# A change to a kernel

A Trainium2 kernel in raw Bass. Each change is traced through the code before it is run; then its result is given, and at the end why.

## The inputs

From the reference program:

~~~python
kernel_name = 'mk_adaln_attn_ffn_d4_seqx_r8_b33b12'
~~~

The reference program's inputs, by name, type and shape:

~~~text
x: float32 [4, 256, 256]
fside_BxSxS_0: float32 [4, 256, 256]
cond_512: float32 [4, 64]
L0_cond_w: float32 [256]
L0_cond_u: float32 [256]
L0_attn_qkv_w: float32 [768, 256]
L0_attn_qkv_norm_w: float32 [256]
L0_attn_proj_w: float32 [256, 256]
L0_attn_proj_norm_w: float32 [256]
L0_attn_norm_w: float32 [256]
L0_attn_s: float32 [16]
L0_cond2_w: float32 [256]
L0_cond2_u: float32 [256]
L0_ffn_router_w: float32 [8, 256]
L0_ffn_w_gate_up: float32 [8, 256, 1024]
L0_ffn_w_down: float32 [8, 512, 256]
L0_ffn_shared_gate_up: float32 [256, 1024]
L0_ffn_shared_down: float32 [512, 256]
L1_cond_w: float32 [256]
L1_cond_u: float32 [256]
L1_attn_global_tokens: float32 [1, 16, 256]
L1_attn_ln_scale: float32 [256]
L1_attn_ln_bias: float32 [256]
L1_attn_Wq: float32 [256, 256]
L1_attn_Wk: float32 [256, 256]
L1_attn_Wv: float32 [256, 256]
L1_attn_Wo: float32 [256, 256]
L1_cond2_w: float32 [256]
L1_cond2_u: float32 [256]
L1_ffn_Wg: float32 [8, 256]
L1_ffn_W1: float32 [896, 256]
L1_ffn_W2: float32 [256, 896]
L1_ffn_W3: float32 [896, 256]
L1_ffn_A1: float32 [8, 32, 256]
L1_ffn_B1: float32 [8, 896, 32]
L1_ffn_A2: float32 [8, 32, 896]
L1_ffn_B2: float32 [8, 256, 32]
L1_ffn_A3: float32 [8, 32, 256]
L1_ffn_B3: float32 [8, 896, 32]
L2_cond_w: float32 [256]
L2_cond_u: float32 [256]
L2_attn_w_qkv: float32 [5120, 256]
L2_attn_w_o: float32 [256, 2048]
L2_attn_q_norm_w: float32 [128]
L2_attn_q_norm_b: float32 [128]
L2_attn_k_norm_w: float32 [128]
L2_attn_k_norm_b: float32 [128]
L2_cond2_w: float32 [256]
L2_cond2_u: float32 [256]
L2_ffn_w_gate_up: float32 [1408, 256]
L2_ffn_w_down: float32 [256, 704]
L3_cond_w: float32 [256]
L3_cond_u: float32 [256]
L3_attn_norm_w: float32 [256]
L3_attn_W_skip: float32 [512, 256]
L3_attn_W_in: float32 [512, 256]
L3_attn_conv_w: float32 [512, 1, 4]
L3_attn_conv_b: float32 [512]
L3_attn_Wd1: float32 [128, 512]
L3_attn_Wd2: float32 [512, 128]
L3_attn_bd2: float32 [512]
L3_attn_WB: float32 [16, 512]
L3_attn_WC: float32 [16, 512]
L3_attn_A_log: float32 [512, 16]
L3_attn_W_D: float32 [512]
L3_attn_W_out: float32 [256, 512]
L3_cond2_w: float32 [256]
L3_cond2_u: float32 [256]
L3_ffn_rg_w: float32 [16, 256]
L3_ffn_ru_w: float32 [16, 256]
L3_ffn_extra_scale: float32 [16]
L3_ffn_extra_bias: float32 [16]
L3_ffn_Wg: float32 [16, 176, 256]
L3_ffn_Wu: float32 [16, 176, 256]
L3_ffn_Wd: float32 [16, 256, 176]
L3_ffn_Sg: float32 [352, 256]
L3_ffn_Su: float32 [352, 256]
L3_ffn_Sd: float32 [256, 352]
~~~

## The kernel

This version passes the check below. Parts that the changes do not touch are left out, as marked.

~~~python
import concourse.bass as bass
from concourse import mybir
F32 = mybir.dt.float32
BF16 = mybir.dt.bfloat16
F32R = mybir.dt.float32r
U32 = mybir.dt.uint32
ALU = mybir.AluOpType
ACT = mybir.ActivationFunctionType
AX = mybir.AxisListType.X
P = 128
C = 256
CT = C // P
NB, T = 4, 256
TOK = NB * T
TT = TOK // P
HALF = 512
NH = TOK // HALF
NCOND = 8
ROUND = 1.5 * 2.0 ** 23
# ... lines 20 to 25 stand in the diff
    return slice(i * n, (i + 1) * n)
def flat(a):
    return a.rearrange("p a b -> p (a b)")
class Steps:
    def __init__(self, nc, name):
        self.sem, self.n = nc.alloc_semaphore(name), 0
    def tick(self):
        self.n += 1
        return self.n
class Signal:
    def __init__(self, sem, base=0):
        self.sem, self.base, self.total = sem, base, base
    def up(self, n=1):
        self.total += n
        return self.sem
    def at(self, n):
        return self.sem, self.base + n
class Kernel:
    def __init__(self, nc, d, out):
        self.nc, self.d, self.out = nc, d, out
        self.base = (nc.sbuf_base + 63) // 64 * 64
        self.signals, self.spare, self.kept = {}, [], set()
        self.v_steps, self.a_steps = Steps(nc, "vector_steps"), Steps(nc, "scalar_steps")
        self.fences = nc.alloc_semaphore("stage_fence")
        self.pairs = [nc.alloc_psum_tensor(f"bank{i}", [P, 2, 512], F32) for i in range(4)]
        self.banks = [self.pairs[i // 2][:, i % 2, :] for i in range(8)]
        b = self.buf
        self.XT, self.XC = b("residual", [P, CT, TOK]), b("conditioned", [P, CT, TOK])
        self.ident, self.identb = b("ident", [P, P]), b("identb", [P, P], BF16)
        self.ones = b("ones", [P, P])
        self.vecs = b("vecs", [P, d["vecs"].shape[1]])
        self.eps = b("eps", [P, 4])
        self.tf, self.gain = b("tf", [P, NB]), b("gain", [P, NB])
        self.decay = b("decay", [P, NCOND, CT, NB])
        self.factor_at = [self.base + i * 4 * CT * TOK for i in range(3)]
        self.factors = [b(f"factor{i}", [P, CT, TOK]) for i in range(3)]
        self.low = self.base
        self.kv, self.kvg = b("side", [P, CT, TOK]), b("side_gain", [P, CT, TOK])
        self.ek, self.ekv = b("ek", [P, CT, TOK]), b("ekv", [P, CT, TOK])
        first = self.base
        self.m_cond = b("cond", [P, NB, d["cond"].shape[1]])
        self.at(first)
        self.euk_at = self.base
        self.euk = b("wkv_euk", [P, TOK])
        self.nf, self.df = b("wkv_nf", [P, TOK]), b("wkv_df", [P, TOK])
        self.backward_at = self.base
# ... lines 72 to 77 stand in the diff
            size *= n
        a = self.nc.alloc_sbuf_tensor_at(name, shape, dt, offset=self.base)
        self.base += (size + 31) // 32 * 32
        return a
    def at(self, base):
        self.base = base
    def __getitem__(self, name):
        if name not in self.signals:
            self.signals[name] = Signal(*self.spare.pop(0)) if self.spare else Signal(self.nc.alloc_semaphore(name))
        return self.signals[name]
    def software(self, *names):
        for name in names:
            self.signals[name] = Signal(self.nc.alloc_semaphore(name))
            self.kept.add(name)
    def retire(self, *prefixes):
        for name in [n for n in self.signals if n.startswith(prefixes) and n not in self.kept]:
            old = self.signals.pop(name)
            self.spare.append((old.sem, old.total))
    def vcol(self, name, n=0):
        at = self.d["vec_offsets"][name] + n
        return self.vecs[:, at:at + 1]
    def eps_col(self, v):
        return self.eps[:, EPS[v]:EPS[v] + 1]
    def v_tick(self):
        return self.v_steps.tick()
    def a_tick(self):
        return self.a_steps.tick()
def arrive(k, e):
    e.drain().then_inc(k.fences, 1)
def leave(k, e, n):
    e.wait_ge(k.fences, 4 * n)
def mm(e, out, pairs, start=True, stop=True):
    last = None
    for n, (lhs, rhs) in enumerate(pairs):
        last = e.matmul(out, lhs, rhs, start=start and n == 0, stop=stop and n == len(pairs) - 1, skip_group_check=True)
    return last
# ... lines 114 to 122 stand in the diff
        e.tensor_scalar(k.euk[:, :], k.kv[:, ct, :], k.vcol("cond_u", l * CT + ct), 30.0, ALU.add, ALU.min).then_inc(k["wkv_exponent"].up(), 1)
        yield
        for b in range(NB):
            dec = k.decay[:, l, ct, b:b + 1]
            now, later = slice(b * T, (b + 1) * T), slice(b * T + 1, (b + 1) * T)
            for x, before, behind in ((k.ekv, k.nf, nb), (k.ek, k.df, db)):
                xs = x[:, ct, now]
                e.tensor_tensor_scan(before[:, later], xs[:, 0:T - 1], dec.to_broadcast([P, T - 1]), 0.0, ALU.add, ALU.mult).then_inc(k.v_steps.sem, 1)
                k.v_tick()
                yield
                e.tensor_tensor_scan(behind[:, now][:, ::-1], dec.to_broadcast([P, T]), xs[:, ::-1], 0.0, ALU.mult, ALU.add).then_inc(k.v_steps.sem, 1)
                scanned = k.v_tick()
                yield
            if b == 1 and at:
                wkv_finish(k, e, jobs[at - 1])
                yield
        e.wait_ge(k.v_steps.sem, scanned)
        e.tensor_tensor(nb[:, :], nb[:, :], k.nf[:, :], ALU.add).then_inc(k.v_steps.sem, 1)
        num = k.v_tick()
        yield
        e.tensor_tensor(db[:, :], db[:, :], k.df[:, :], ALU.add).then_inc(k.v_steps.sem, 1)
        den = k.v_tick()
        yield
        e.wait_ge(*k["wkv_euk"].at(j + 1))
        e.wait_ge(k.v_steps.sem, den)
        e.tensor_tensor(db[:, :], db[:, :], k.euk[:, :], ALU.add).then_inc(k.v_steps.sem, 1)
        den = k.v_tick()
        yield
        e.tensor_tensor(k.euk[:, :], k.euk[:, :], k.kvg[:, ct, :], ALU.mult).then_inc(k.v_steps.sem, 1)
        own = k.v_tick()
        yield
        e.wait_ge(k.v_steps.sem, den)
        e.tensor_scalar(db[:, :], db[:, :], 1e-8, None, ALU.max).then_inc(k["wkv_den"].up(), 1)
        yield
        e.wait_ge(k.v_steps.sem, own)
        e.tensor_tensor(nb[:, :], nb[:, :], k.euk[:, :], ALU.add).then_inc(k["wkv_num"].up(), 1)
        yield
        if not at:
            yield
    wkv_finish(k, e, jobs[-1])
# ... lines 163 to 175 stand in the diff
        for _ in range(WKV_STEPS - 1):
            yield
        e.wait_ge(*k["wkv_den"].at(j + 1))
        e.activation(db[:, :], db[:, :], ACT.Ln).then_inc(k.a_steps.sem, 1)
        e.wait_ge(k.a_steps.sem, k.a_tick())
        e.activation(db[:, :], db[:, :], ACT.Exp, scale=-1.0).then_inc(k["wkv_inverse"].up(), 1)
        yield
def step(background, n):
    for _ in range(n):
        next(background, None)
def run_out(background):
    for _ in background:
        pass
def condition_scalar(k, e, l):
    for h in range(NH):
        if l:
            e.wait_ge(*k["residual"].at(2 * l + h - 1))
        else:
# ... lines 194 to 200 stand in the diff
def conditioned(k, e, l, h):
    e.wait_ge(*k["conditioned"].at(2 * l + h + 1))
NORM_TILES = (2, 4, 4, 2, 2)
def norm_scalar(k, e, n, src, sq, rs, eps, first, each):
    signal, before = first
    for h in range(NH):
        e.wait_ge(*signal.at(before + each * (h + 1)))
        e.activation(sq[:, :, half(h)], src[:, :, half(h)], ACT.Square).then_inc(k["squares"].up(), 1)
    for h in range(NH):
        e.wait_ge(*k["square_sums"].at(2 * n + h + 1))
        e.activation(rs[:, half(h)], k.banks[6 + h][:, :], ACT.Ln, scale=1.0 / C, bias=k.eps_col(eps)).then_inc(k.a_steps.sem, 1)
        e.wait_ge(k.a_steps.sem, k.a_tick())
        e.activation(rs[:, half(h)], rs[:, half(h)], ACT.Exp, scale=-0.5).then_inc(k["inverse_root"].up(), 1)
def norm_tensor(k, e, n, sq):
    for h in range(NH):
        e.wait_ge(*k["squares"].at(2 * n + h + 1))
        mm(e, k.banks[6 + h][:, :], [(k.ones[:, :], sq[:, ct, half(h)]) for ct in range(NORM_TILES[n])]).then_inc(k["square_sums"].up(), 1)
def norm_vector(k, e, n, src, rs, wname, dst):
    for h in range(NH):
        e.wait_ge(*k["inverse_root"].at(2 * n + h + 1))
        for ct in range(NORM_TILES[n]):
            last = e.scalar_tensor_tensor(dst[:, ct, half(h)], src[:, ct, half(h)], k.vcol(wname, ct), rs[:, half(h)], ALU.mult, ALU.mult)
        last.then_inc(k["normed"].up(), 1)
def add_residual(k, e, h, ct, bank):
    o = k.XT[:, ct, half(h)]
    added = e.tensor_tensor(o, o, bank[:, :], ALU.add)
    if ct == CT - 1:
        added.then_inc(k["residual"].up(), 1)
def start_sync(k, e):
    d = k.d
    e.dma_start(k.vecs[:, :], d["vecs"]).then_inc(k["load_side"].up(16), 16)
# ... lines 232 to 235 left out
def start_vector(k, e):
# ... lines 237 to 243 left out
    for ct in range(CT):
# ... lines 245 to 262 left out
    for ct in range(CT):
# ... lines 264 to 267 left out
    run_out(wkv_vector(k, e, [(0, 0), (0, 1)]))
# ... lines 269 to 276 left out
    for ct in range(CT):
        e.wait_ge(*k["side_capped"].at(ct + 1))
        e.activation(k.ek[:, ct, :], k.ek[:, ct, :], ACT.Exp).then_inc(k["side_exp"].up(), 1)
class Linear:
    PAIRS = [(b, t, jj) for b in range(NB) for t in range(4) for jj in range(2)]
    NPR = 3
    def __init__(self, k):
# ... lines 284 to 288 left out
        self.q4, self.k4 = b("l0_q4", [P, 4, TOK]), b("l0_k4", [P, 4, TOK])
        self.v = b("l0_v", [P, TT, 2 * C])
        self.partq, self.partp = b("l0_partq", [P, 2]), b("l0_partp", [P, 2])
        self.rs = b("l0_rs", [P, TOK])
        low = k.base
        self.sq = b("l0_sq", [P, CT, TOK])
# ... lines 295 to 322 left out
def linear_vector(k, e):
# ... lines 324 to 338 left out
    background = wkv_vector(k, e, [(1, 0), (1, 1)])
    e.wait_ge(*k["l0_masks"].at(32))
    for n, (b, t, jj) in enumerate(m.PAIRS):
# ... lines 342 to 346 left out
        step(background, 2)
    run_out(background)
# ... lines 349 to 352 left out
        for ct in range(CT):
# ... lines 354 to 363 left out
def linear_scalar(k, e):
    m = k.linear
    e.wait_ge(*k["constants"].at(5))
    first = wkv_scalar(k, e, [(0, 0), (0, 1)])
    step(first, 1)
# ... lines 369 to 371 left out
    run_out(first)
    condition_scalar(k, e, 0)
    norm_scalar(k, e, 0, k.XC, m.sq, m.rs, 2.0 ** -23, (k["conditioned"], 0), 1)
# ... lines 375 to 378 left out
    background = wkv_scalar(k, e, [(1, 0), (1, 1)])
    for n, (b, t, jj) in enumerate(m.PAIRS):
# ... lines 381 to 384 left out
        step(background, 2)
# ... lines 386 to 388 left out
    run_out(background)
    norm_scalar(k, e, 1, m.q4, m.k4, m.rs, 1e-6, (k["l0_out"], 0), 8)
    norm_scalar(k, e, 2, m.q4, m.k4, m.rs, 2.0 ** -23, (k["normed"], 2), 1)
def linear_tensor(k, e):
    m, banks = k.linear, k.banks
    e.wait_ge(*k["constants"].at(5))
    for n, part in enumerate((m.partq, m.partp)):
# ... lines 396 to 444 left out
        for ct in range(CT):
            mm(e, banks[2 * h + ct][:, :], [(m.wp[:, n, tile(ct)], m.q4[:, n, half(h)]) for n in range(4)]).then_inc(k["l0_projected"].up(), 1)
def token_logits_tensor(k, e, l, w, n, done):
    for tt in range(TT):
        if tt % 4 == 0:
            conditioned(k, e, l, tt // 4)
# ... lines 451 to 483 left out
class Top1:
    E, F = 8, 512
    FT = F // P
    BLOCKS = TOK // P + E - 1
    NG, ND, NX = 3, 4, 3
    def __init__(self, k):
# ... lines 490 to 492 left out
        self.sorted = k.nc.dram_tensor("m0_sorted", [self.BLOCKS * P, C], F32).ap()
        self.results = k.nc.dram_tensor("m0_results", [self.BLOCKS * P, C], F32).ap()
# ... lines 495 to 588 left out
def top1_vector(k, e):
# ... lines 590 to 599 left out
    background = wkv_vector(k, e, [(2, 0), (2, 1), (3, 0), (3, 1)])
    for n in range(4):
        top1_shared_product(k, e, n)
        step(background, 2)
    top1_shared_add(k, e, 0)
    for s in range(m.BLOCKS):
# ... lines 606 to 608 left out
        step(background, 6)
    for n in range(4, 8):
        top1_shared_product(k, e, n)
        step(background, 2)
    top1_shared_add(k, e, 1)
    run_out(background)
# ... lines 615 to 625 left out
def top1_scalar(k, e):
# ... lines 627 to 633 left out
    background = wkv_scalar(k, e, [(2, 0), (2, 1), (3, 0), (3, 1)])
    for n in range(4):
        top1_shared_silu(k, e, n)
        step(background, 2)
# ... lines 638 to 643 left out
    for s in range(m.BLOCKS + 2):
# ... lines 645 to 664 left out
        if s < m.BLOCKS:
            step(background, 6)
    for n in range(4, 8):
        top1_shared_silu(k, e, n)
        step(background, 2)
    run_out(background)
# ... lines 671 to 680 left out
        at = bass.IndirectOffsetOnAxis(ap=m.row_at[:, s:s + 1], axis=0)
# ... lines 682 to 769 left out
class Banded:
# ... lines 771 to 776 left out
    def __init__(self, k):
        k.at(k.factor_at[2])
        b = k.buf
        self.xn = b("b_xn", [P, CT, TOK])
# ... lines 781 to 785 left out
        self.o4 = b("b_o4", [P, 4, TOK])
# ... lines 787 to 793 left out
        self.vw = b("b_vw", [P, TOK // 32, C])
        low = k.base
        self.rs = b("b_rs", [P, TOK])
# ... lines 797 to 801 left out
        self.rows = k.nc.dram_tensor("b_values", [NB, 3 * self.Q + T, C], F32).ap()
# ... lines 803 to 808 left out
def banded_sync(k, e):
# ... lines 810 to 819 left out
    for i in range(2):
        e.dma_start(m.vw[64 * i + 48:64 * i + 64, :, :], m.vg[:, :].unsqueeze(1).to_broadcast([m.NG, TOK // 32, C])).then_inc(k["load_b_vg"].up(16), 16)
# ... lines 822 to 953 left out
def banded_pool(k, e):
# ... lines 955 to 963 left out
    for h in range(NH):
        conditioned(k, e, 2, h)
# ... lines 966 to 970 left out
def banded_tensor(k, e):
    m, banks = k.banded, k.banks
    for h in range(NH):
        conditioned(k, e, 2, h)
# ... lines 975 to 1023 left out
            for i in range(4):
                last = e.transpose(banks[2][:, tile(i)], flat(m.s[o % m.NS][:, 2 * i:2 * i + 2, :]), k.ident[:, :])
            last.then_inc(k["b_turned"].up(), 1)
        if n < m.GROUPS:
            _, hh, g = banded_place(n)
            e.wait_ge(*(k["b_first_blocks"].at(n + 1) if n < 4 else k["b_blocks"].at(n - 3)))
            e.wait_ge(*k["b_keys"].at(3 * (n // 4) + 3))
            if n >= 2:
                e.wait_ge(*k["b_shifted"].at(n - 1))
            e.wait_ge(*k["b_mask_ready"].at(2))
            e.matmul(banks[n % 2][:, :], m.hot[:, :], m.msk[:, n % 2, :], start=True, stop=False, skip_group_check=True)
            for w in range(8):
                at = 2 * (w % 4) + w // 4
                last = e.matmul(banks[n % 2][:, tile(at, m.KEYS)], m.qb[hh][:, 8 * g + w, :], m.kw[hh][:, 8 * g + w, :], start=False, stop=True, skip_group_check=True)
            last.then_inc(k["b_scores"].up(), 1)
        if o >= 0:
            h, hh, g = banded_place(o)
            out = k.pairs[2 + o % 2]
            e.wait_ge(*k["b_turned_out"].at(o + 1))
            e.wait_ge(*k["load_b_vg"].at(32))
            e.wait_ge(*k[f"load_b_v{2 * h + g // 2}"].at(192))
            if o < 2:
                e.wait_ge(*k["b_queries"].at(1))
                e.wait_ge(*k["b_keys"].at(6))
            else:
                e.wait_ge(*k["b_out"].at(4 * (o - 2) + 4))
            for w in range(8):
                i, j = w % 2, w // 2
                rows = slice(64 * i, 64 * i + 64)
                last = e.matmul(out[:, i, tile(j)], m.vw[rows, 16 * h + 4 * g + j, tile(hh)], m.pt[o % 2][rows, j, :], start=True, stop=True, skip_group_check=True)
            last.then_inc(k["b_mixed"].up(), 1)
# ... lines 1055 to 1060 stand in the diff
    def __init__(self, k):
        k.at(k.high)
        b, E, F, FT = k.buf, self.E, self.F, self.FT
        self.wr = b("r_wr", [P, CT, E])
        self.w1, self.w3, self.w2 = b("r_w1", [P, CT, F]), b("r_w3", [P, CT, F]), b("r_w2", [P, FT, C])
        self.b1, self.b3, self.a2, self.b2 = b("r_b1", [P, CT, F]), b("r_b3", [P, CT, F]), b("r_a2", [P, FT, C]), b("r_b2", [P, CT, C])
        self.rows = b("r_rows", [18, TOK])
        self.a1, self.a3 = b("r_a1", [P, CT, C]), b("r_a3", [P, CT, C])
        self.sel, self.selx = b("r_sel", [18, 2, P]), b("r_selx", [18, 2, CT, P])
        low = k.base
        self.revi, self.pr = b("r_revi", [P, TT, E]), b("r_pr", [P, TT, E])
        self.hot, self.tmp = b("r_hot", [P, TT, 18]), b("r_tmp", [P, 2, TT, 16])
        self.st = b("r_st", [P, 4, TT])
        k.at(low)
        after = k.base
        k.at(k.factor_at[2])
        self.maskx = b("r_maskx", [P, 2, CT, HALF])
        k.at(after)
        self.rwb = b("r_rwb", [P, 2, HALF])
        self.am = [[b(f"r_am{i}{j}", [P, CT, HALF]) for j in range(2)] for i in range(2)]
        self.ys = b("r_ys", [P, FT, HALF])
        self.y = [[b(f"r_y{i}{j}", [P, HALF]) for j in range(3)] for i in range(2)]
        self.sl = [b(f"r_sl{i}", [P, HALF]) for i in range(2)]
        self.md, self.u2, self.u3 = self.sl, self.am[0][0], [self.am[0][1][:, c, :] for c in range(CT)]
    def order(self):
        out = []
        for ft in range(self.FT + 1):
            if ft < self.FT:
                out.append((ft, 0))
            if ft > 0:
                out.append((ft - 1, 1))
        return out
def lora_sync(k, e):
    m, d = k.lora, k.d
    e.dma_start(m.wr[:, :, :], d["r_router"]).then_inc(k["load_r_router"].up(16), 16)
    e.dma_start(m.revi[:, :, :], d["revi8"]).then_inc(k["load_r_router"].up(16), 16)
    for a, name in ((m.a1, "r_a1"), (m.a3, "r_a3"), (m.sel, "r_sel")):
        e.dma_start(a[:, :, :], d[name]).then_inc(k["load_r_first"].up(16), 16)
# ... lines 1099 to 1104 stand in the diff
        return a.unsqueeze(2).to_broadcast([P, TT, n])
    def settled():
        e.wait_ge(k.v_steps.sem, k.v_tick())
    pr, st, hot = m.pr[:, :, :], m.st, m.hot
    e.wait_ge(*k["r_logits"].at(1))
    e.tensor_copy(flat(pr), banks[0][:, 0:TT * E]).then_inc(k.v_steps.sem, 1)
    settled()
    e.tensor_reduce(st[:, 0, :], pr, AX, ALU.max).then_inc(k.v_steps.sem, 1)
    settled()
    e.tensor_tensor(pr, pr, bc(st[:, 0, :]), ALU.subtract).then_inc(k["r_shifted"].up(), 1)
    e.wait_ge(*k["r_exp"].at(1))
    e.tensor_reduce(st[:, 0, :], pr, AX, ALU.add).then_inc(k.v_steps.sem, 1)
    settled()
    e.reciprocal(st[:, 0, :], st[:, 0, :]).then_inc(k.v_steps.sem, 1)
    settled()
    e.tensor_tensor(pr, pr, bc(st[:, 0, :]), ALU.mult).then_inc(k.v_steps.sem, 1)
    n = k.v_tick()
    e.wait_ge(*k["load_r_router"].at(32))
    n = pick_top(k, e, pr, None, hot[:, :, 0:8], m.revi[:, :, :], m.tmp, E, n)
    n = pick_top(k, e, pr, hot[:, :, 0:8], hot[:, :, 8:16], m.revi[:, :, :], m.tmp, E, n)
    e.wait_ge(k.v_steps.sem, n)
    for i in range(2):
        e.tensor_tensor(m.tmp[:, 1, :, 0:8], pr, hot[:, :, 8 * i:8 * i + 8], ALU.mult).then_inc(k.v_steps.sem, 1)
        settled()
        e.tensor_reduce(st[:, i, :], m.tmp[:, 1, :, 0:8], AX, ALU.add).then_inc(k.v_steps.sem, 1)
        settled()
    e.tensor_tensor(st[:, 2, :], st[:, 0, :], st[:, 1, :], ALU.add).then_inc(k.v_steps.sem, 1)
    settled()
    e.reciprocal(st[:, 2, :], st[:, 2, :]).then_inc(k.v_steps.sem, 1)
    settled()
    for i in range(2):
        e.tensor_tensor(hot[:, :, 16 + i], st[:, i, :], st[:, 2, :], ALU.mult).then_inc(k["r_hot"].up(), 1)
    n = rows_vector(k, e, 18, m.rows, k["r_rows_turned"])
    e.wait_ge(k.v_steps.sem, n)
# ... lines 1139 to 1145 stand in the diff
            e.wait_ge(k.v_steps.sem, k.v_tick())
            for j in range(2):
                e.wait_ge(*k["r_low"].at(4 * h + 2 * c + j + 1))
                for i in range(2):
                    src = m.md[c][:, :] if i else m.maskx[:, 0, c, :]
                    e.tensor_tensor(m.am[i][j][:, c, :], src, banks[4 + j][:, :], ALU.mult).then_inc(k["r_low_masked"].up(), 1)
        for x, (ft, i) in enumerate(units):
            n = 14 * h + x
            b = 2 * (ft % 2)
            e.wait_ge(*k["r_gate"].at(n + 1))
            e.tensor_tensor(m.sl[i][:, :], m.sl[i][:, :], banks[b + 1][:, :], ALU.mult).then_inc(k["r_product"].up(), 1)
            e.wait_ge(*k["r_product"].at(n + 1))
            if ft >= 3:
# ... lines 1159 to 1165 stand in the diff
            k.v_tick()
            e.tensor_tensor(m.u3[c], m.maskx[:, 1, c, :], banks[6 + c][:, :], ALU.mult).then_inc(k.v_steps.sem, 1)
            n = k.v_tick()
        e.wait_ge(k.v_steps.sem, n)
        for c in range(CT):
            e.tensor_tensor(m.u2[:, c, :], m.u2[:, c, :], m.u3[c], ALU.add).then_inc(k["r_low_sum"].up(), 1)
        run_out(background)
        if h:
            arrive(k, e)
        for c in range(CT):
            e.wait_ge(*k["r_down"].at(2 * h + c + 1))
            add_residual(k, e, h, c, banks[4 + c])
def lora_scalar(k, e):
    m, banks = k.lora, k.banks
    e.wait_ge(*k["r_shifted"].at(1))
    e.activation(m.pr[:, :, :], m.pr[:, :, :], ACT.Exp).then_inc(k["r_exp"].up(), 1)
# ... lines 1182 to 1188 stand in the diff
            e.wait_ge(*k["r_spread"].at(6 * h + i + 1))
            e.copy(m.rwb[:, i, :], banks[i][:, :]).then_inc(k["r_spread_out"].up(), 1)
        for c in range(CT):
            for i in range(2):
                e.wait_ge(*k["r_spread"].at(6 * h + 2 + 2 * c + i + 1))
                e.copy(m.maskx[:, i, c, :], banks[2 + i][:, :]).then_inc(k["r_spread_out"].up(), 1)
        for x, (ft, i) in enumerate(units):
            n = 14 * h + x
            e.wait_ge(*k["r_up"].at(n + 1))
            before = [y for y in range(x) if units[y][1] == i]
# ... lines 1199 to 1205 stand in the diff
    for h in range(NH):
        at = {u: n for n, u in enumerate(m.order())}
        if h:
            e.wait_ge(*k["r_down"].at(2 * h))
        for ft in range(m.FT):
            e.wait_ge(*k["r_weighted"].at(14 * h + max(at[ft, 0], at[ft, 1]) + 1))
            e.tensor_tensor(m.ys[:, ft, :], m.y[0][ft % 3][:, :], m.y[1][ft % 3][:, :], ALU.add).then_inc(k["r_y_sum"].up(), 1)
def lora_tensor(k, e):
    m, banks, FT = k.lora, k.banks, k.lora.FT
    e.wait_ge(*k["load_r_router"].at(32))
    token_logits_tensor(k, e, 3, m.wr, m.E, k["r_logits"])
    e.wait_ge(*k["r_hot"].at(2))
    rows_tensor(k, e, m.hot, 18, k["r_rows_turned"])
    e.wait_ge(*k["r_rows_ready"].at(1))
    e.wait_ge(*k["load_r_first"].at(64))
    units = m.order()
    at = {u: n for n, u in enumerate(units)}
    for h in range(NH):
        if h:
            e.wait_ge(*k["r_product"].at(14))
        for i in range(2):
            mm(e, banks[i][:, :], [(m.sel[:, i, :], m.rows[:, half(h)])]).then_inc(k["r_spread"].up(), 1)
        for c in range(CT):
            for i in range(2):
                if c:
                    e.wait_ge(*k["r_spread_out"].at(6 * h + 2 + i + 1))
                mm(e, banks[2 + i][:, :], [(m.selx[:, i, c, :], m.rows[:, half(h)])]).then_inc(k["r_spread"].up(), 1)
            for j, w in enumerate((m.a1, m.a3)):
                if c:
                    e.wait_ge(*k["r_low_masked"].at(8 * h + 2 * j + 2))
                elif h:
# ... lines 1237 to 1246 left out
        for x, (ft, i) in enumerate(units):
# ... lines 1248 to 1253 left out
            for j, (w, lw) in enumerate(((m.w1, m.b1), (m.w3, m.b3))):
# ... lines 1255 to 1265 left out
        e.wait_ge(*k["r_low_sum"].at(2 * h + 2))
        for c in range(CT):
            mm(e, banks[4 + c][:, :], [(m.w2[:, ft, tile(c)], m.ys[:, ft, :]) for ft in range(FT)] +
               [(m.b2[:, x, tile(c)], m.u2[:, x, :]) for x in range(CT)]).then_inc(k["r_down"].up(), 1)
class Grouped:
    D, KV, R = 128, 4, 4
    SC = float(128) ** -0.5
    STEPS = 4 * NH
    UNITS = 8
    PASSES = STEPS + 2
    W = P + T
    def __init__(self, k):
        b, D, R = k.buf, self.D, self.R
        k.at(k.high)
        self.w1, self.w2 = b("q_w1", [P, 11, C]), b("q_w2", [P, CT, 704])
        self.staged = k.base
        k.at(k.high)
        self.wqk, self.wgv = b("g_wqk", [P, CT, (R + 1) * D]), b("g_wgv", [P, CT, (R + 1) * D])
        self.sq, self.turn = [b(f"g_sq{i}", [P, HALF]) for i in range(2)], [b(f"g_turn{i}", [P, HALF]) for i in range(2)]
        self.rs = b("g_rs", [P, R + 1, HALF])
        self.wo = b("g_wo", [P, R, C])
        self.rc, self.rsn, self.msk = b("g_rc", [P, T]), b("g_rsn", [P, T]), b("g_msk", [P, self.W])
        self.q, self.th = [b(f"g_q{i}", [P, R + 1, HALF]) for i in range(2)], [b(f"g_th{i}", [P, R, HALF]) for i in range(2)]
        self.v = [b(f"g_v{i}", [P, HALF]) for i in range(2)]
        self.mean, self.st = b("g_mean", [P, CT * (R + 1)]), b("g_st", [P, 3, 2 * self.UNITS])
        self.pp = [b(f"g_p{i}", [P, self.W]) for i in range(self.UNITS)]
        self.pt = [b(f"g_pt{i}", [P, HALF]) for i in range(2)]
def both(a):
    return a.rearrange("p (b t) -> p b t", b=2)
def table(a):
    return a.unsqueeze(1).to_broadcast([a.shape[0], 2, T])
# ... lines 1297 to 1305 stand in the diff
        if g > 1:
            e.wait_ge(*k["g_down"].at(4 * g - 4))
        if g:
            e.dma_start(m.wo[:, :, :], d["g_wo"][g - 1]).then_inc(k["load_g_wo"].up(16), 16)
            e.wait_ge(*k["g_gate"].at(8 * g))
        e.dma_start(m.wgv[:, :, :], d["g_gv"][g]).then_inc(k["load_g_gv"].up(16), 16)
    e.wait_ge(*k["g_down"].at(4 * m.KV - 4))
    e.dma_start(m.wo[:, :, :], d["g_wo"][m.KV - 1]).then_inc(k["load_g_wo"].up(16), 16)
    e.wait_ge(*k["g_projected"].at(10 * m.KV))
    e.wait_ge(*k["g_gate"].at(8 * m.KV))
    e.wait_ge(*k["g_sums"].at(10 * m.KV))
    e.dma_start(m.w1[:, :, :], d["q_w1"]).then_inc(k["load_q_up"].up(16), 16)
    e.wait_ge(*k["g_roped"].at(10 * m.KV))
    e.dma_start(m.w2[:, :, :], d["q_w2"]).then_inc(k["load_q_down"].up(16), 16)
def grouped_pieces(m, n):
    return (n if n < m.STEPS else None), (n - 1 if 0 < n <= m.STEPS else None), (n - 2 if n > 1 else None)
def grouped_turn(s, new, now, old):
    if s in (5, 7) and now is not None:
        return now, 0, (s - 5) // 2
    if s == 0 and old is not None:
        return old, 0, 2
    if 1 <= s <= 3 and old is not None:
        return old, 1, s - 1
    return None
def grouped_centre(k, e, g):
    m, D = k.grouped, k.grouped.D
    heads = m.wqk[:, :, :].rearrange("p c (h d) -> p (c h) d", d=D)
    e.wait_ge(*k["load_g_qk"].at(16 * (g + 1)))
    e.reduce_sum(m.mean[:, :], heads, AX).then_inc(k.v_steps.sem, 1)
    e.wait_ge(k.v_steps.sem, k.v_tick())
    e.tensor_scalar(m.mean[:, :], m.mean[:, :], 1.0 / D, None, ALU.mult).then_inc(k.v_steps.sem, 1)
# ... lines 1337 to 1351 left out
def grouped_greatest(k, e, a, u):
# ... lines 1353 to 1356 left out
        e.wait_ge(*k["g_turned"].at(6 * (a - 1) + 3 * (u // 4) + 3))
    for i, cols in enumerate((slice(0, P), slice(P, m.W))):
        e.tensor_tensor_reduce(s[:, cols], k.banks[3 + n % 2][:, cols], m.msk[:, cols], 1.0, -BIG, ALU.add, ALU.max,
                               m.st[:, 0, c + i:c + i + 1]).then_inc(k["g_greatest"].up(), 1)
    e.wait_ge(*k["g_greatest"].at(2 * n + 2))
    e.tensor_scalar(m.st[:, 0, c:c + 2], m.st[:, 0, c:c + 2], -m.SC, None, ALU.mult).then_inc(k["g_shift"].up(), 1)
def grouped_normal(k, e, a, u):
    m, n = k.grouped, 8 * a + u
    s, c = m.pp[u], 2 * u
    e.wait_ge(*k["g_exp"].at(2 * n + 2))
    e.reciprocal(m.st[:, 2, c:c + 2], m.st[:, 1, c:c + 2]).then_inc(k.v_steps.sem, 1)
    e.wait_ge(k.v_steps.sem, k.v_tick())
    for i, cols in enumerate((slice(0, P), slice(P, m.W))):
        e.tensor_scalar(s[:, cols], s[:, cols], m.st[:, 2, c + i:c + i + 1], None, ALU.mult).then_inc(k["g_normal"].up(), 1)
def grouped_gate(k, e, a, b, t):
    m = k.grouped
    th = m.th[a % 2][:, :, b * T + t * P:b * T + (t + 1) * P]
    e.wait_ge(*k["g_mixed"].at(6 * a + 3 * b + (3 if t else 1)))
    e.wait_ge(*k["g_tanh"].at(4 * a + 4))
    e.scalar_tensor_tensor(th, th, 1.0, k.banks[6][:, :].rearrange("p (h q) -> p h q", h=m.R), ALU.add, ALU.mult).then_inc(k["g_gated"].up(), 1)
def grouped_add(k, e, l, c):
    m, o = k.grouped, k.XT[:, c, half(l % 2)]
    e.wait_ge(*k["g_down"].at(2 * l + c + 1))
    e.scalar_tensor_tensor(o, k.banks[7][:, :], 0.5, o, ALU.mult, ALU.add).then_inc(k["g_added"].up(), 1)
    if l >= m.STEPS - 2 and c == CT - 1:
        e.drain().then_inc(k["residual"].up(), 1)
def grouped_values(k, e, f):
    m = k.grouped
    e.wait_ge(*k["g_value"].at(f + 1))
    if f >= 2:
        e.wait_ge(*k["g_mixed"].at(6 * f - 6))
# ... lines 1388 to 1394 stand in the diff
        new, now, old = grouped_pieces(m, n)
        for s in range(m.UNITS):
            if s == 7 and new is not None:
                grouped_scale(k, e, new, 0)
# ... lines 1399 to 1405 stand in the diff
                grouped_rope(k, e, now, 1)
            if s == 0 and now is not None:
                grouped_rope(k, e, now, 2)
            if s == 1 and old is not None:
                grouped_gate(k, e, old, 0, 1)
            if s in (2, 4) and old is not None:
                grouped_gate(k, e, old, 1, s // 2 - 1)
            if now is not None:
                grouped_greatest(k, e, now, s)
            if s and s != 7 and now is not None:
                grouped_normal(k, e, now, s - 1)
            if s == 0 and now is not None:
                grouped_scale(k, e, now, 3)
                grouped_scale(k, e, now, 4)
            if s == 0 and old is not None:
                grouped_normal(k, e, old, m.UNITS - 1)
            if s in (1, 2) and now is not None:
                grouped_rope(k, e, now, 2 + s)
            if s == 5 and new is not None:
                grouped_values(k, e, new)
            if s == 6 and now is not None:
                grouped_gate(k, e, now, 0, 0)
            if s == 6 and n % 2 and n // 2 + 1 < m.KV:
                grouped_centre(k, e, n // 2 + 1)
            if s == 7 and new is not None:
                grouped_rope(k, e, new, 0)
# ... lines 1432 to 1439 stand in the diff
    e.copy(m.q[f % 2][:, j, :], k.banks[(9 * f + j) % 2][:, :]).then_inc(k["g_copied"].up(), 1)
def grouped_square(k, e, f, j):
    m, n = k.grouped, 5 * f + j
    e.wait_ge(*k["g_copied"].at(n + 1))
    if n >= 2:
        e.wait_ge(*k["g_sums"].at(n - 1))
    e.activation(m.sq[n % 2][:, :], m.q[f % 2][:, j, :], ACT.Square).then_inc(k["g_square"].up(), 1)
def grouped_variance(k, e, f, j):
    m, n = k.grouped, 5 * f + j
    e.wait_ge(*k["g_sums"].at(n + 1))
    if f:
        e.wait_ge(*k["g_roped"].at(n - 4))
    e.activation(m.rs[:, j, :], k.banks[2][:, :], ACT.Identity, scale=1.0 / m.D, bias=k.eps_col(1e-6)).then_inc(k["g_variance"].up(), 1)
def grouped_root(k, e, f, first, last):
    m = k.grouped
    rs = m.rs[:, first:last, :]
    e.wait_ge(*k["g_variance"].at(5 * f + last))
    e.activation(rs, rs, ACT.Ln).then_inc(k.a_steps.sem, 1)
    e.wait_ge(k.a_steps.sem, k.a_tick())
    e.activation(rs, rs, ACT.Exp, scale=-0.5).then_inc(k["g_root"].up(), 1)
def grouped_affine(k, e, f, j):
    m, r = k.grouped, k.grouped.rs[:, j, :]
    wn, bn = ("g_qn_w", "g_qn_b") if j else ("g_kn_w", "g_kn_b")
    e.wait_ge(*k["g_scaled"].at(5 * f + j + 1))
    e.activation(r, r, ACT.Identity, scale=k.vcol(wn), bias=k.vcol(bn)).then_inc(k["g_affine"].up(), 1)
def grouped_exp(k, e, a, u):
    m, n = k.grouped, 8 * a + u
    s, c = m.pp[u], 2 * u
    e.wait_ge(*k["g_shift"].at(n + 1))
    for i, cols in enumerate((slice(0, P), slice(P, m.W))):
        e.activation(s[:, cols], s[:, cols], ACT.Exp, bias=m.st[:, 0, c + i:c + i + 1], scale=m.SC,
                     accum_out=m.st[:, 1, c + i:c + i + 1]).then_inc(k["g_exp"].up(), 1)
def grouped_turned_out(k, e, a, b, j):
    m, n = k.grouped, 6 * a + 3 * b + j
    e.wait_ge(*k["g_turned"].at(n + 1))
    if n >= 2:
        e.wait_ge(*k["g_mixed"].at(n - 1))
    e.copy(m.pt[n % 2][:, :], k.banks[5][:, :]).then_inc(k["g_turned_out"].up(), 1)
def grouped_tanh(k, e, f, i):
    m = k.grouped
    e.wait_ge(*k["g_gate"].at(4 * f + i + 1))
    if f >= 2:
        e.wait_ge(*k["g_down"].at(2 * f - 2))
# ... lines 1483 to 1489 stand in the diff
            turn = grouped_turn(s, new, now, old)
            if s == 7 and new is not None:
                grouped_tanh(k, e, new, 0)
                grouped_tanh(k, e, new, 1)
                grouped_affine(k, e, new, 0)
                grouped_affine(k, e, new, 1)
            if new is not None and 1 <= s <= 5:
                grouped_square(k, e, new, s - 1)
            if turn is not None:
                grouped_turned_out(k, e, *turn)
            if new is not None and 2 <= s <= 5:
                grouped_variance(k, e, new, s - 2)
            if s == 0 and now is not None:
                grouped_tanh(k, e, now, 3)
                grouped_affine(k, e, now, 3)
            if s == 6 and new is not None:
                grouped_variance(k, e, new, 4)
                grouped_root(k, e, new, 0, m.R + 1)
            if s == 7 and now is not None:
                grouped_exp(k, e, now, 6)
            if s == 7 and new is not None:
                grouped_tanh(k, e, new, 2)
                grouped_affine(k, e, new, 2)
            if s != 6 and now is not None:
                grouped_exp(k, e, now, s)
            if s == 0 and now is not None:
# ... lines 1516 to 1524 stand in the diff
    for f in range(m.STEPS):
        for j in range(m.R + 1):
            n, r = 5 * f + j, m.rs[:, j, :]
            e.wait_ge(*k["g_affine"].at(n + 1))
            if n:
                e.wait_ge(*k["g_sin"].at(n))
            e.tensor_tensor(both(m.q[f % 2][:, j, :]), both(r), table(m.rc[:, :]), ALU.mult).then_inc(k["g_cos"].up(), 1)
            if n >= 2:
                e.wait_ge(*k["g_roped"].at(n - 1))
            e.wait_ge(*k["g_cos"].at(n + 1))
            e.tensor_tensor(both(m.turn[n % 2][64:P, :]), both(r[0:64, :]), table(m.rsn[0:64, :]), ALU.mult).then_inc(k["g_sin"].up(), 1)
def grouped_free(k, e, f, i):
    x = 9 * f + i - 2
    if x >= 0:
        g, i = divmod(x, 9)
        e.wait_ge(*(k["g_copied"].at(5 * g + i + 1) if i < 5 else k["g_tanh"].at(4 * g + i - 4)))
    return k.banks[x % 2]
def grouped_project(k, e, f, j):
    m, D = k.grouped, k.grouped.D
    hd = j - 1 if j else m.R
    conditioned(k, e, 4, f % 2)
    e.wait_ge(*k["g_centred"].at(f // 2 + 1))
    bank = grouped_free(k, e, f, j)
    mm(e, bank[:, :], [(m.wqk[:, c, hd * D:(hd + 1) * D], k.XC[:, c, half(f % 2)]) for c in range(CT)]).then_inc(k["g_projected"].up(), 1)
def grouped_project_gate(k, e, f, i):
    m, D = k.grouped, k.grouped.D
    e.wait_ge(*k["load_g_gv"].at(16 * (f // 2 + 1)))
    bank = grouped_free(k, e, f, 5 + i)
    mm(e, bank[:, :], [(m.wgv[:, c, i * D:(i + 1) * D], k.XC[:, c, half(f % 2)]) for c in range(CT)]).then_inc(k["g_gate"].up(), 1)
def grouped_project_values(k, e, f):
# ... lines 1555 to 1561 left out
        at = (f % 2) * 4 + x
# ... lines 1563 to 1609 left out
        new, now, old = grouped_pieces(m, n)
# ... lines 1611 to 1635 left out
    I = 704
# ... lines 1637 to 1641 left out
        b, I, IT = k.buf, self.I, self.IT
# ... lines 1643 to 1670 left out
def quantised_vector(k, e):
    m, banks, I = k.quantised, k.banks, k.quantised.I
    for o in range(m.OT + CT):
        up = o < m.OT
# ... lines 1675 to 1682 left out
    for n in range(TT + 5):
# ... lines 1684 to 1705 left out
        if 0 <= tt < TT:
            i = tt % 2
            for b, (c, w) in enumerate(m.CHUNKS):
# ... lines 1709 to 1717 left out
def quantised_scalar(k, e):
    m, banks, I = k.quantised, k.banks, k.quantised.I
    pb = [banks[6][:, :].bitcast(BF16), banks[7][:, :].bitcast(BF16)]
    for o in range(m.OT + CT):
        up = o < m.OT
# ... lines 1723 to 1732 left out
    e.wait_ge(*k["conditioned"].at(12))
# ... lines 1734 to 1760 left out
def quantised_tensor(k, e):
    m, banks, I = k.quantised, k.banks, k.quantised.I
# ... lines 1763 to 1774 left out
    e.wait_ge(*k["conditioned"].at(12))
# ... lines 1776 to 1778 left out
    for n in range(TT + 5):
# ... lines 1780 to 1796 left out
        if 0 <= tt < TT:
# ... lines 1798 to 1805 left out
            for b, (c_, w) in enumerate(m.CHUNKS):
# ... lines 1807 to 1823 left out
class Selective:
# ... lines 1825 to 1828 left out
    def __init__(self, k):
# ... lines 1830 to 1834 left out
        self.u, self.dl, self.du, self.sp = [b(n, [P, ET, TOK]) for n in ("s_u", "s_dl", "s_du", "s_sp")]
        self.y, self.sk = self.dl, self.sp
        self.bc3, self.pick3 = b("s_bc3", [6 * N, TOK], BF16), b("s_pick3", [6 * N, 2 * N], BF16)
        self.rs, self.r1 = b("s_rs", [P, TOK]), b("s_r1", [P, TOK])
# ... lines 1839 to 1841 left out
        self.sq = b("s_sq", [P, CT, TOK])
        self.up = [[b(f"s_up{h}{et}", [P, 2, T + 3]) for et in range(ET)] for h in range(NH)]
        k.at(low)
        self.rep = b("s_rep", [P, N, HALF])
        k.at(max(k.base, low + 2 * 4 * TOK + 8 * 2080))
# ... lines 1847 to 1854 left out
    up, n = m.up[h][et], 4 * (4 * h + et)
# ... lines 1856 to 1952 left out
    for ct in range(CT):
        selective_add(k, e, 1, ct)
def selective_scalar(k, e):
    m, banks, ET = k.selective, k.banks, k.selective.ET
    norm_scalar(k, e, 4, k.XC, m.sq, m.rs, 1e-5, (k["conditioned"], 12), 1)
# ... lines 1958 to 1993 left out
    for n, (h, et, np) in enumerate(m.JOBS):
# ... lines 1995 to 2022 left out
def selective_pool(k, e):
    m = k.selective
    for n, (h, et, np) in enumerate(m.JOBS):
# ... lines 2026 to 2128 left out
    for ct in range(CT):
        project(1, ct)
class Top4:
    E, I, K = 16, 176, 4
# ... lines 2133 to 2136 left out
    def __init__(self, k):
# ... lines 2138 to 2141 left out
        self.rows, self.rows3 = b("e_rows", [E, TOK]), b("e_rows3", [96, TOK], BF16)
        self.lg = b("e_lg", [P, TT, 2 * E])
        self.pr, self.bi, self.hot, self.tk = [b(n, [P, TT, E]) for n in ("e_pr", "e_bi", "e_hot", "e_tk")]
        self.tmp, self.st, self.middle = b("e_tmp", [P, 2, TT, 16]), b("e_st", [P, TT]), b("e_middle", [E, TOK], BF16)
# ... lines 2146 to 2148 left out
        self.xs = [b(f"e_xs{i}", [P, CT, TOK], F32R) for i in range(2)]
# ... lines 2150 to 2269 left out
def top4_scalar(k, e):
    m, banks, E = k.top4, k.banks, k.top4.E
    pr = m.pr[:, :, :]
    for h in range(NH):
        conditioned(k, e, 7, h)
# ... lines 2275 to 2478 left out
        for ct in range(2):
# ... lines 2480 to 2520 left out
    ofs, at = {}, 0
# ... lines 2522 to 2574 left out
def kernel(**inputs):
# ... lines 2576 to 2581 left out
    d = {k: nc.dram_tensor("in_" + k, v.shape, mybir.dt.from_np(v.dtype), kind="ExternalInput").ap()
         for k, v in arrays.items()}
    d["vec_offsets"] = offsets
    out = nc.dram_tensor("out_x", [128, 2, 1024], F32, kind="ExternalOutput").ap()
# ... lines 2586 to 2589 left out
~~~

## The check

Each version is built for the chip and then run in the instruction-level simulator with its race detector on. The run must end, and the outputs must be finite and agree with the reference within bounds. A version can fail by a data race, a semaphore race, a deadlock, NaN or inf, wrong values, a read of memory that it has not written, or a refusal by the build. The simulator fills memory that was never written with NaN and refuses most reads of bytes that still belong to an earlier tile.

## Change 1, to the kernel above

~~~diff
--- before.py
+++ after.py
@@ -20,6 +20,8 @@
 BIG = 1e30
 EPS = {2.0 ** -23: 0, 1e-6: 1, 1e-5: 2, 1.0: 3}
 SLOT = (0, 1, 0, 1, 0, 1, 2, 0)
+WKV_ORDER = (0, 1, 2, 3, 4, 6, 7, 5)
+KEPT = ((6, 0), (6, 1), (7, 0), (7, 1))
 def half(h):
     return slice(h * HALF, (h + 1) * HALF)
 def tile(i, n=P):
@@ -72,6 +74,7 @@
         self.nb = [b(f"wkv_nb{i}", [P, TOK]) for i in range(2)]
         self.db = [b(f"wkv_db{i}", [P, TOK]) for i in range(2)]
         self.high = self.base
+        self.kept_factors = nc.dram_tensor("kept_factors", [len(KEPT), P, TOK], F32).ap()
     def buf(self, name, shape, dt=F32):
         size = 4 if dt in (F32, F32R, U32) else 2
         for n in shape[1:]:
@@ -114,9 +117,11 @@
 def split_pairs(ws, xs):
     return [(a, b) for w, x in zip(ws, xs) for a, b in ((w[0], x[0]), (w[0], x[1]), (w[1], x[0]))]
 WKV_STEPS = 24
+def wkv_count(l, ct):
+    return 2 * WKV_ORDER.index(l) + ct
 def wkv_vector(k, e, jobs):
     for at, (l, ct) in enumerate(jobs):
-        j = 2 * l + ct
+        j = wkv_count(l, ct)
         nb, db = k.nb[j % 2], k.db[j % 2]
         if j:
             e.wait_ge(*k["wkv_num"].at(j))
@@ -163,13 +168,15 @@
     yield
 def wkv_finish(k, e, job):
     l, ct = job
-    j = 2 * l + ct
+    j = wkv_count(l, ct)
+    if l in (5, 7):
+        e.wait_ge(*k["factor_kept"].at(16 * (j - wkv_count(6, 0) - 1)))
     e.wait_ge(*k["wkv_inverse"].at(j + 1))
     e.wait_ge(*k["wkv_num"].at(j + 1))
-    e.tensor_tensor(k.factors[SLOT[l]][:, ct, :], k.nb[j % 2][:, :], k.db[j % 2][:, :], ALU.mult).then_inc(k["factor_ready"].up(), 1)
+    e.tensor_tensor(k.factors[1 if l > 4 else SLOT[l]][:, ct, :], k.nb[j % 2][:, :], k.db[j % 2][:, :], ALU.mult).then_inc(k["factor_ready"].up(), 1)
 def wkv_scalar(k, e, jobs):
     for l, ct in jobs:
-        j = 2 * l + ct
+        j = wkv_count(l, ct)
         db = k.db[j % 2]
         e.wait_ge(*k["wkv_exponent"].at(j + 1))
         e.activation(k.euk[:, :], k.euk[:, :], ACT.Exp).then_inc(k["wkv_euk"].up(), 1)
@@ -194,7 +201,10 @@
             e.wait_ge(*k["load_x"].at(32))
         e.activation(k.XC[:, :, half(h)], k.XT[:, :, half(h)], ACT.Sigmoid).then_inc(k["sigmoid"].up(), 1)
 def condition_vector(k, e, l):
-    e.wait_ge(*k["factor_ready"].at(2 * l + 2))
+    if l > 5:
+        e.wait_ge(*k["factor_back"].at(16 * (2 * l - 10)))
+    else:
+        e.wait_ge(*k["factor_ready"].at(wkv_count(l, 1) + 1))
     for h in range(NH):
         e.wait_ge(*k["sigmoid"].at(2 * l + h + 1))
         e.tensor_tensor(k.XC[:, :, half(h)], k.XC[:, :, half(h)], k.factors[SLOT[l]][:, :, half(h)], ALU.mult).then_inc(k["conditioned"].up(), 1)
@@ -1055,6 +1065,7 @@
     e.wait_ge(*k["b_out"].at(64))
     for c in range(CT):
         finish(1, c, banks[c])
+LORA_JOBS = ([(4, 0), (4, 1), (6, 0), (6, 1)], [(7, 0), (7, 1), (5, 0), (5, 1)])
 class Lora:
     E, F = 8, 896
     FT = F // P
@@ -1099,6 +1110,9 @@
     e.dma_start(m.selx[:, :, :, :], d["r_selx"]).then_inc(k["load_r_first"].up(16), 16)
     for a, name in ((m.w1, "r_w1"), (m.w3, "r_w3"), (m.b1, "r_b1"), (m.b3, "r_b3"), (m.a2, "r_a2"), (m.b2, "r_b2"), (m.w2, "r_w2")):
         e.dma_start(a[:, :, :], d[name]).then_inc(k["load_r"].up(16), 16)
+    for n, (l, ct) in enumerate(KEPT):
+        e.wait_ge(*k["factor_ready"].at(wkv_count(l, ct) + 1))
+        e.dma_start(k.kept_factors[n], k.factors[1][:, ct, :]).then_inc(k["factor_kept"].up(16), 16)
 def lora_vector(k, e):
     m, banks, E = k.lora, k.banks, k.lora.E
     def bc(a, n=E):
@@ -1139,7 +1153,7 @@
     e.drain().then_inc(k["r_rows_ready"].up(), 1)
     units = m.order()
     for h in range(NH):
-        background = wkv_vector(k, e, [(4 + h, 0), (4 + h, 1)])
+        background = wkv_vector(k, e, LORA_JOBS[h])
         for c in range(CT):
             e.wait_ge(*k["r_spread_out"].at(6 * h + 2 + 2 * c + 2))
             e.tensor_tensor(m.md[c][:, :], m.maskx[:, 1, c, :], m.maskx[:, 0, c, :], ALU.subtract).then_inc(k.v_steps.sem, 1)
@@ -1159,7 +1173,7 @@
                 e.wait_ge(*k["r_second"].at(14 * h + 2 * (ft - 3) + 3))
                 e.wait_ge(*k["r_y_sum"].at(7 * h + ft - 3 + 1))
             e.tensor_tensor(m.y[i][ft % 3][:, :], m.sl[i][:, :], m.rwb[:, i, :], ALU.mult).then_inc(k["r_weighted"].up(), 1)
-            step(background, 4)
+            step(background, 7)
         e.wait_ge(*k["r_second"].at(14 * h + 14))
         for c in range(CT):
             e.tensor_tensor(m.u2[:, c, :], m.maskx[:, 0, c, :], banks[4 + c][:, :], ALU.mult).then_inc(k.v_steps.sem, 1)
@@ -1182,7 +1196,7 @@
     units = m.order()
     e.wait_ge(*k["r_rows_ready"].at(1))
     for h in range(NH):
-        background = wkv_scalar(k, e, [(4 + h, 0), (4 + h, 1)])
+        background = wkv_scalar(k, e, LORA_JOBS[h])
         if h:
             e.wait_ge(*k["r_low_sum"].at(2))
         for i in range(2):
@@ -1199,7 +1213,7 @@
             if before:
                 e.wait_ge(*k["r_weighted"].at(14 * h + before[-1] + 1))
             e.activation(m.sl[i][:, :], banks[2 * (ft % 2)][:, :], ACT.Silu).then_inc(k["r_gate"].up(), 1)
-            step(background, 4)
+            step(background, 7)
         run_out(background)
 def lora_pool(k, e):
     m = k.lora
@@ -1297,9 +1311,13 @@
 def grouped_sync(k, e):
     m, d = k.grouped, k.d
     e.dma_start(m.wqk[:, :, :], d["g_qk"][0]).then_inc(k["load_g_qk"].up(16), 16)
+    e.wait_ge(*k["factor_kept"].at(16 * len(KEPT)))
     for a, name in ((m.rc, "rope_cos"), (m.rsn, "rope_sin"), (m.msk, "causal")):
         e.dma_start(a[:, :], d[name]).then_inc(k["load_g"].up(16), 16)
     for g in range(m.KV):
+        if g == 1:
+            for n, (l, ct) in enumerate(KEPT):
+                e.dma_start(k.factors[SLOT[l]][:, ct, :], k.kept_factors[n]).then_inc(k["factor_back"].up(16), 16)
         if g:
             e.wait_ge(*k["g_projected"].at(10 * g))
             e.dma_start(m.wqk[:, :, :], d["g_qk"][g]).then_inc(k["load_g_qk"].up(16), 16)
@@ -1388,7 +1406,6 @@
     e.tensor_copy(m.v[f % 2][:, :], k.banks[7][:, :]).then_inc(k["g_values_out"].up(), 1)
 def grouped_vector(k, e):
     m = k.grouped
-    background = wkv_vector(k, e, [(6, 0), (6, 1), (7, 0), (7, 1)])
     grouped_centre(k, e, 0)
     e.wait_ge(*k["load_g"].at(48))
     for n in range(m.PASSES):
@@ -1399,7 +1416,6 @@
                 grouped_scale(k, e, new, 1)
             if s in (6, 7) and old is not None:
                 if n == m.PASSES - 1 and s == 6:
-                    run_out(background)
                     arrive(k, e)
                 grouped_add(k, e, old, s - 6)
             if s == 0 and now is not None:
@@ -1432,8 +1448,6 @@
                 grouped_scale(k, e, new, 2)
             if s == 7 and now is not None:
                 grouped_normal(k, e, now, 6)
-            if new is not None and 3 <= s < 7:
-                step(background, 3)
 def grouped_copy(k, e, f, j):
     m = k.grouped
     e.wait_ge(*k["g_projected"].at(5 * f + j + 1))
@@ -1483,7 +1497,6 @@
     e.activation(m.th[f % 2][:, i, :], k.banks[(9 * f + 5 + i) % 2][:, :], ACT.Tanh, scale=0.5).then_inc(k["g_tanh"].up(), 1)
 def grouped_scalar(k, e):
     m = k.grouped
-    background = wkv_scalar(k, e, [(6, 0), (6, 1), (7, 0), (7, 1)])
     for n in range(m.PASSES):
         new, now, old = grouped_pieces(m, n)
         for s in range(m.UNITS):
@@ -1516,9 +1529,6 @@
                 grouped_affine(k, e, now, 4)
             if new is not None and s < 5:
                 grouped_copy(k, e, new, s)
-            if new is not None and 3 <= s < 7:
-                step(background, 3)
-    run_out(background)
 def grouped_pool(k, e):
     m = k.grouped
     e.wait_ge(*k["load_g"].at(48))
~~~

### Trace

1. Diff inventory.
- `WKV_ORDER`, `KEPT`, `wkv_count`: the job index j now follows the order 0,1,2,3,4,6,7,5.
- `kept_factors`: new DRAM scratch `[4, P, TOK]` F32.
- `wkv_vector`, `wkv_scalar`: j comes from `wkv_count`.
- `wkv_finish`: layers 5 and 7 wait on `factor_kept`; every layer above 4 writes `factors[1]`.
- `condition_vector`: layers 6 and 7 wait on `factor_back`, the others on `factor_ready`.
- `LORA_JOBS`: four jobs per half, seven steps per unit instead of four.
- `lora_sync`: four stores from `factors[1]` to DRAM, signal `factor_kept`.
- `grouped_sync`: a wait for `factor_kept` 64, and four loads at g == 1 into `factors[2]` and `factors[0]`, signal `factor_back`.
- Grouped vector and scalar: background work removed.

2. Job numbers. `WKV_ORDER.index` gives 4→4, 6→5, 7→6, 5→7, so (4,·) = 8,9; (6,·) = 10,11; (7,·) = 12,13; (5,·) = 14,15. `LORA_JOBS` issues 8,9,10,11 and then 12,13,14,15. The counters `wkv_num`, `wkv_euk`, `wkv_den`, `wkv_inverse` and `factor_ready` rise by one per job in that order, and `nb[j % 2]` keeps alternating. `vcol(..., l * CT + ct)` and `k.decay[:, l, ct, ...]` still use l. The numbering holds.

3. Do the two background generators still match? Vector segments per job: 1 exponent, 16 scans, 1 finish or filler, then num, den, euk add, own, max, num add: 1+16+1+6 = 24, equal to `WKV_STEPS`. Scalar has 23 yields plus one, also 24. A half has 14 units, 14·7 = 98 steps against 4·24 = 96. In each unit scalar gates first and then steps; vector steps after its product. Scalar's `wkv_den` wait sits in segment 23 and vector produces it in segment 22; vector's `wkv_euk` wait is served by scalar's segment 0. No cycle appears.

4. Overwriting `factors[1]`. Its old content is layer 3's factor, read by `condition_vector` on the Vector engine before the Lora work on that same queue, with many waits between. Finish of (6,0) and (6,1) writes ct 0 and ct 1. `condition_vector(5)` waits for `factor_ready.at(16)`, the last job, and `SLOT[5]` is 1. That value is right.

5. Can `wkv_finish` and `lora_sync` deadlock? Sync waits `factor_ready` 11, 12, 13, 14 for the four stores. Vector waits `16 * (j - 11)`: j = 12 → 16, 13 → 32, 14 → 48, 15 → 64. The store of (6,0) needs only job 10, so finish 12 can proceed; the store of (7,0) needs job 12, so finish 14 can proceed. No cycle.

6. Does `factor_kept >= 16` prove that store 0 has read `factors[1][:, 0, :]`? Store 0 is issued after `factor_ready` 11, store 1 after `factor_ready` 12. Between them sync has no wait on `factor_kept`. Finish of (6,1), which raises `factor_ready` to 12, does not wait on it either, as the test is `if l in (5, 7)`. So both stores can be in flight on one semaphore when vector reaches finish (7,0).

7. The Trainium skill's DMA page states that a DMA's 16 is counted by engines that finish independently, that two DMAs in flight on one semaphore let the lower wait pass on the later one's increments, and that completion is not FIFO per issuing engine. Here value 16 may be met by a mix of increments from store 0 and store 1. The wait is then not tied to store 0, and the following write of `factors[1][:, 0, :]` may hit a store still reading. The wait of 32 for job 13 is safe from this: store 2 needs `factor_ready` 13, given by finish (7,0).

8. Later values of the same counter. Finish (7,1) waits 32, so stores 0 and 1 are both complete before `factor_ready` 14 lets store 3 go. Finish (5,0) waits 48 while stores 2 and 3 may both be in flight: the same ambiguity a second time. Finish (5,1) waits 64, the total, and is sound.

9. The return path. Four loads go out back to back on `factor_back`. `condition_vector(6)` waits `16 * 2 = 32`, with nothing between loads 1 and 2. Value 32 is again below the total of all four. `condition_vector(7)` waits 64, which is sound.

10. What orders the loads into `factors[0]` after its old reader? `factors[0]` holds layer 4's factor, read by `condition_vector(4)`. Before the g == 1 block sync waits only for `factor_kept` 64, because at g == 0 neither `if g` nor `if g > 1` runs; the `g_projected` wait comes after the block. `factor_kept` 64 follows job 13, inside Lora's second half. Could a stage fence help? The driver's lines are left out, but vector's `arrive` in `lora_vector` stands before `add_residual` of half 1, and `condition_vector(4)` half 1 needs that residual through `sigmoid`. A vector arrival therefore cannot cover that read. The loads of (7,0) and (7,1) are unordered against it: a second fault, a write-after-read race.

11. `factors[2]` on the return. In Lora `maskx` lies at `factor_at[2]`, last read on vector by the `u2` and `u3` products before `arrive`. If sync takes the fence before Grouped this is covered; that call is not printed.

12. DRAM scratch: each `kept_factors[n]` is `[P, TOK]`, matching `factors[..][:, ct, :]`; the wait for 64 precedes the reads. Shapes and dtypes agree, and the issuer is sync with plain copies, so the operands are legal.

13. Removed blocks: the Grouped background carried only its own waits, on wkv signals and on `vector_steps` and `scalar_steps`. `factor_ready` still reaches 16 in Lora, where `run_out(background)` precedes `arrive`. Nothing else hangs on the removed lines.

14. Weighing. Two kinds of fault remain. The partial waits on `factor_kept` (16 and 48) are met in Lora's second half, and the partial wait on `factor_back` much later. The unordered load over `factors[0]` arises at the Lora to Grouped turn, after the first of those waits. The earliest is the wait of 16 that two stores' increments can satisfy, so a semaphore race is the forecast, with the data race on `factors[0]` close behind should the detector treat one queue's increments as ordered.

Verdict before the run: it fails with a semaphore race (chance of passing: 8 in 100).

### Result

The version failed with a semaphore race.

~~~text
SemaphoreRace: DVE (I-4507) waits for semaphore $156 m0_up >= 33, which can be met by SP (I-3744) (incremented it to 33) and also by SP (I-3746) (incremented it to 49): on hardware the wait may pass after either.
~~~

## Trying a fix

Steps 6 and 7 found this: the reused semaphore `m0_up` starts at 17, so 33 is `factor_kept` 16, and 49 is the second store's. Each store must wait for its predecessor. Step 8 names the same slip; step 10's early loads need `g_projected` 10 first.

~~~diff
--- before.py
+++ after.py
@@ -1112,4 +1112,6 @@
         e.dma_start(a[:, :, :], d[name]).then_inc(k["load_r"].up(16), 16)
     for n, (l, ct) in enumerate(KEPT):
+        if n:
+            e.wait_ge(*k["factor_kept"].at(16 * n))
         e.wait_ge(*k["factor_ready"].at(wkv_count(l, ct) + 1))
         e.dma_start(k.kept_factors[n], k.factors[1][:, ct, :]).then_inc(k["factor_kept"].up(16), 16)
@@ -1316,10 +1318,12 @@
         e.dma_start(a[:, :], d[name]).then_inc(k["load_g"].up(16), 16)
     for g in range(m.KV):
-        if g == 1:
-            for n, (l, ct) in enumerate(KEPT):
-                e.dma_start(k.factors[SLOT[l]][:, ct, :], k.kept_factors[n]).then_inc(k["factor_back"].up(16), 16)
         if g:
             e.wait_ge(*k["g_projected"].at(10 * g))
             e.dma_start(m.wqk[:, :, :], d["g_qk"][g]).then_inc(k["load_g_qk"].up(16), 16)
+        if g == 1:
+            for n, (l, ct) in enumerate(KEPT):
+                if n:
+                    e.wait_ge(*k["factor_back"].at(16 * n))
+                e.dma_start(k.factors[SLOT[l]][:, ct, :], k.kept_factors[n]).then_inc(k["factor_back"].up(16), 16)
         if g > 1:
             e.wait_ge(*k["g_down"].at(4 * g - 4))
~~~

Every later increment on `factor_kept` and `factor_back` now follows the increments that an earlier wait counted. `g_projected` 10 follows both halves of `conditioned` for layer 4, hence the last reads of `factors[0]` and of Lora's `maskx`. The new waits name only earlier transfers or projections that need no returned factor, so no cycle arises, and no space or count changes. The remaining risk is a reader of the factor slots in left-out lines. Chance of passing: 85 in 100.

The patched version passed the check.

The pass shows that the race is gone from the check; the version was not run on a chip. The patch cures the fault. With one shared semaphore and the waits of 16, 32 and 48, all three store waits are needed, but the load waits at `n` 1 and 3 add order that the 32 and 64 waits do not need. Overlap is given up, between stores and between loads. "Each store must wait" is too strong: separate semaphores would also serve. "starts at 17" is inferred from 33 - 16, as the lines that raise `m0_up` are left out; a start of 1 would make it the wait of 32 and the third store, which is the same fault. The `g_projected` move is not proven alone, and "need" is too strong there: a wait for `conditioned` 10 would order the loads as well.

## Why change 1 failed

The deciding rule is on the Trainium skill's DMA page: two DMAs in flight on one semaphore can fill a lower count together. A later increment is safe if it is ordered after the wait, or after the increments that the wait counted; here the second store was ordered after neither.

Before the change the Vector engine both wrote and read the factors, so no DMA count was involved.

On hardware (not run) finish (7,0) could overwrite `factors[1][:, 0, :]` while store (6,0) still reads it.

The trace in hindsight. Step 6 decided it, with step 7's rule. Step 7 is false at "The wait of 32 for job 13 is safe from this": finish (7,0) raises `factor_ready` to 13 before finish (7,1) waits 32, so store (7,0) can be in flight too. Step 8's "so stores 0 and 1 are both complete" falls with it, its "a second time" is the third (16, 32, 48), and step 14's "(16 and 48)" omits 32. Step 3's "vector produces it in segment 22" is 21 for the first job of each list, where the filler comes last. Step 10's second fault, the load over `factors[0]`, is settled neither by the message nor by a run of its own. The patched version closes it by issuing the loads after `g_projected` 10, which follows layer 4's last `conditioned`. Steps 10 and 11 lean on unprinted driver calls.

To carry over. When a change puts several DMAs on one semaphore, check for each wait below the total whether every later DMA is ordered after that wait or after the increments that it counts, following the producer's earlier increments as well as the issuer's own waits.
